# Recommender forward pass: embedding lookup, feature interaction and top MLP

A Trainium2 kernel in raw Bass, and a series of changes to it. Each change is traced through the code, then its result is given.

The kernel handles a batch of 2048 in eight groups of 256. Nine small embedding tables stay in SBUF: the vector engine compares group numbers in `ids_b` with row numbers to build one-hot planes, `pick_rows` multiplies them on the tensor engine with the tables split into three bf16 parts, and `keep_rows` masks and sums the places into `e`. The other fields are fetched into `e` by indirect DMAs from the GpSimd queue. The scalar engine spreads `e` and empties PSUM, the vector engine multiplies windows with `x0`, and the tensor engine contracts the products and runs the top layers. Hand-placed semaphores such as `hot_made`, `rows_picked`, `rows_masked` and `rows_kept` order the engines, and also order dependent instructions on one engine.

## The inputs

The reference program's inputs, by name, type and shape:

~~~text
dense_ctx: float32 [2048, 16]
ids: int32 [2048, 16]
tbl_0: float32 [12500, 16]
tbl_1: float32 [1250, 16]
tbl_2: float32 [1250, 16]
tbl_3: float32 [125000, 16]
tbl_4: float32 [1000, 16]
tbl_5: float32 [1250, 16]
tbl_6: float32 [12500, 16]
tbl_7: float32 [1000, 16]
tbl_8: float32 [12500, 16]
tbl_9: float32 [125000, 16]
tbl_10: float32 [1000, 16]
tbl_11: float32 [12500, 16]
tbl_12: float32 [1250, 16]
tbl_13: float32 [1000, 16]
tbl_14: float32 [125000, 16]
tbl_15: float32 [1000, 16]
r_x0: float32 [2048, 39, 16]
W_top1: float32 [272, 512]
b_top1: float32 [512]
W_top2: float32 [512, 256]
b_top2: float32 [256]
W_top3: float32 [256, 1]
L0_rec_w: float32 [16, 16, 16]
L0_rec_alpha: float32 [624, 16]
L0_rec_hv: float32 [16, 16, 1]
~~~

## The kernel

This version passes the check below. Parts that the changes do not touch are left out, as marked.

~~~python
from contextlib import ExitStack
import concourse.bass as bass
from concourse import mybir
B, F, S, D, K = 2048, 39, 16, 16, 16
P = 128
HB = 256
NH = B // HB
CH = 2 * HB
NCH = B // CH
UNITS = 2 * ((F + 7) // 8)
BT = CH // P
NT = B // P
FT = (F + 7) // 8
HP = D // 2
QH = HP // 2
CW = 8
ZW = 2 * K
H1, H2 = 512, 256
VOCAB = [12500, 1250, 1250, 125000, 1000, 1250, 12500, 1000, 12500, 125000, 1000, 12500, 1250, 1000, 125000, 1000]
TP = 125
HOT = [4, 1, 2, 5, 12, 7, 10, 13, 15]
N_FIRST = 4
KT = {f: VOCAB[f] // TP for f in HOT}
KT_AT = {f: sum(KT[g] for g in HOT[:n]) for n, f in enumerate(HOT)}
KT_ALL = sum(KT.values())
PACKS = [HOT[:N_FIRST], HOT[N_FIRST:]]
TABLE_LOADS = [[(0, 112), (112, TP)], [(0, TP)]]
PACK_K = [sum(KT[f] for f in pack) for pack in PACKS]
G = 2
GROUP = {f: KT[f] // G for f in HOT}
KINDS = [[1, 2, 5, 12], [4, 7, 10, 13, 15]]
PLACES = [GROUP[fs[0]] for fs in KINDS]
assert all(GROUP[f] == PLACES[kind] for kind in range(2) for f in KINDS[kind])
MASK_AT = [0, len(KINDS[0]) * PLACES[0]]
N_MASK = MASK_AT[1] + len(KINDS[1]) * PLACES[1]
N_PLACES = max(PLACES)
ROUND = float(3 << 22)
def runs(fs):
    found, at = [], 0
    while at < len(fs):
        end = at + 1
        while end < len(fs) and (end == at + 1 or fs[end] - fs[end - 1] == fs[at + 1] - fs[at]):
            end += 1
        found.append((at, end - at, fs[at + 1] - fs[at] if end > at + 1 else 1))
        at = end
    return found
FILLS = []
FIRST_FILLS = {}
for _n in range(8):
    _fills = ([((_t,), (slice(0, 3), slice(0, 1))) for _t in range(2)] + [((_t,), (slice(3, 4), slice(1, 5))) for _t in range(2)]
              if _n == 0 else
              [((_t,), (slice(0, 4), slice(1, 4))) for _t in range(2)] + [((0, 1), (slice(0, 0), slice(0, 5, 4)))])
    FIRST_FILLS[_n] = len(FILLS)
    FILLS += [(_n, *fill) for fill in _fills]
FIRST_FILLS[8] = len(FILLS)
UH = FT
UNIT_OF = [0, 1, 4, 2, 3]
FILL_OF = [0, 0, 1, 2, 2]
FILL_STEPS = [[0, 1], [2], [3, 4]]
FILL_BLOCKS = [[0, 1], [4], [2, 3]]
X_TILES = 3
STEP_TILE = [0, 0, 1, 2, 2]
LAST_STEP = [1, 2, 4]
TILE_LOADS = [1, 2, 1]
TILE_ROWS = [32, 16, 32]
TILE_AT = [0, 64, 32]
X_ROWS = sum(TILE_ROWS)
NX = 5
NPROD = 4
Y_TILES, QT = 4, 32
GATHERED = [[[f for f in fs if f not in HOT] for fs in ([0, 1, 2, 3, 4, 5, 6], [13, 14, 15], [7, 8, 9, 10, 11, 12])] for n in range(NH)]
FILL_PACK = [max([p for p, pack in enumerate(PACKS[:2]) for f in pack if f < top]) for top in (7, 16, 16)]
def _windows():
    found = []
    for ft in range(FT):
        fs = range(8 * ft, min(8 * ft + 8, F))
        found.append(next((base, inner) for base in range(S * D) for inner in range(4, 9)
                          if all(0 <= 256 * f // F - (base + 13 * (f % 8 // 2) + inner * (f % 2))
                                 and (256 * f + 255) // F - (base + 13 * (f % 8 // 2) + inner * (f % 2)) < CW
                                 for f in fs)))
    return found
WINDOWS = _windows()
def window_start(f):
    base, inner = WINDOWS[f // 8]
    return base + 13 * (f % 8 // 2) + inner * (f % 2)
EC = max(window_start(f) for f in range(8 * FT)) + CW
assert max(window_start(f) for f in range(16)) + CW <= 7 * D and min(window_start(f) for f in range(32, F)) >= 13 * D
AT_IDENT, AT_H_MASK, AT_K_MASK, AT_ROW = 0, P, 3 * P, 3 * P + K
N_ROW = G + N_PLACES
N_CONSTS = AT_ROW + N_ROW
STEPS = UH * NH
BEFORE = -1
PLANE_STEPS = {1: [1, 1], 2: [4, 5], 3: [7, 8], **{n: [UH * (n - 1) - 4, UH * (n - 1) - 3] for n in range(4, NH)}}
PICK_STEPS = {1: [2, 2, 3], 2: [6, 7, 7], 3: [9, 10, 11], **{n: [UH * (n - 1) - 2, UH * (n - 1) - 1, UH * (n - 1)] for n in range(4, NH)}}
KEEP_STEPS = {1: [2, 3, 3], 2: [7, 8, 8], 3: [10, 11, 12], **{n: [UH * (n - 1) - 1, UH * (n - 1), UH * (n - 1) + 1] for n in range(4, NH)}}
PLANES, PICKS, KEEPS = {}, {}, {}
for _n in range(1, NH):
    for _g in range(G):
        PLANES.setdefault(PLANE_STEPS[_n][_g], []).append((_n, _g))
    for _i in range(3):
        PICKS.setdefault(PICK_STEPS[_n][_i], []).append(FIRST_FILLS[_n] + _i)
        KEEPS.setdefault(KEEP_STEPS[_n][_i], []).append(FIRST_FILLS[_n] + _i)
def planes_by(n):
    return G * (n + 2)
def kept_at(n, p):
    return 2 * p + 2 if n == 0 else FIRST_FILLS[n + 1]
PE_IDS = 4
JOBS = {BEFORE: [("ids", n, j) for n in range(2) for j in range(0, len(HOT), 2)]}
for _n in range(2, PE_IDS):
    for _j in range(0, len(HOT), 2):
        JOBS.setdefault(2 * _n - 3 + _j // 5, []).append(("ids", _n, _j))
FIRST_JOBS = N_FIRST // 2
IDS_JOBS = (len(HOT) + 1) // 2
for _n in range(NH):
    for _t, _job in [(0, ("l1", _n, 0)), (1, ("l1", _n, 1)), (2, ("l2", _n, 0)), (4, ("l2", _n, 1)), (5, ("l3", _n, 0))]:
        JOBS.setdefault(min(UH * (_n + 1) + _t, STEPS), []).append(_job)
for _s in range(UH, STEPS + 1):
    JOBS.get(_s, []).sort(key=lambda job: job[1])
ALL_JOBS = [job for s in sorted(JOBS) for job in JOBS[s]]
JOB_AT = {job: n for n, job in enumerate(ALL_JOBS)}
def last_ids(n):
    return max(JOB_AT[job] for job in JOB_AT if job[:2] == ("ids", n))
IDLE_TURNS = {(0, 1): 4, (0, 2): 10, (1, 0): 10}
CONTRACTS = {2: [0, 1], 3: [2], 4: [3], 5: [4]}
# ... lines 125 to 127 left out
GATHERS_AFTER = [-1, 1, 2]
def x0_loads(tile):
    return sum(TILE_LOADS[was % X_TILES] for was in range(tile % NX, tile + 1, NX))
CB = 8
CW1, CX = H1 // CB, B // CB
def program(nc, t):
    fp32, bf16, fp16, i32 = mybir.dt.float32, mybir.dt.bfloat16, mybir.dt.float16, mybir.dt.int32
    ALU, ACT = mybir.AluOpType, mybir.ActivationFunctionType
    AX = mybir.AxisListType
    ctx = ExitStack()
    with ctx:
        def sb(name, shape, dt):
            return ctx.enter_context(nc.sbuf_tensor(name, shape, dt))
        def sem(name):
            return ctx.enter_context(nc.semaphore(name))
        banks = [ctx.enter_context(nc.psum_tensor(f"bank{n}", [P, 512], fp32)) for n in range(8)]
        win_bank, o_bank, z_bank, t_bank = banks[0:3], banks[3:5], banks[5], banks[6:8]
        consts = sb("consts", [P, N_CONSTS], fp32)
        ident = consts[:, AT_IDENT:AT_IDENT + P]
        h8_mask = consts[:, AT_H_MASK:AT_H_MASK + 2]
        h4_mask = sb("h4_mask", [P, 2], fp32)
        k_mask = consts[:, AT_K_MASK:AT_K_MASK + K]
        alpha = sb("alpha", [P, FT, K], fp32)
        row_of = sb("row_of", [P, N_ROW], fp32)
        id8 = sb("id8", [len(HOT), len(HOT) + 1], fp32)
        ids_q = sb("ids_q", [len(HOT), B], fp32)
        id_q = sb("id_q", [P, NT, len(HOT)], fp32)
        id_r = sb("id_r", [P, NT, len(HOT)], fp32)
        mask = sb("mask", [P, NT, N_MASK], fp32)
        masked = sb("masked", [P, 2, 512], fp32)
        alpha_r = sb("alpha_r", [P, 2, FT, K], fp32)
        alpha_p = sb("alpha_p", [P, FT, 3, 3 * K], bf16)
        w_hv = sb("w_hv", [P, 2, D + 1], fp32)
        v_dk = sb("v_dk", [P, 2, D], fp32)
        v_diag = sb("v_diag", [P, 2, 2 * P], fp32)
        m_w = sb("m_w", [P, UH, 2 * P], fp32)
        table = sb("table", [TP, KT_ALL, D], fp32)
        parts = sb("parts", [TP, 3, KT_ALL, D], bf16)
        ids_all = sb("ids_all", [P, NT, S], i32)
        ids_half = sb("ids_half", [len(HOT), B], fp16)
        pick = sb("pick", [len(HOT), len(HOT)], fp16)
        ids_b = sb("ids_b", [P, 2, len(HOT), HB], fp16)
        onehot = sb("onehot", [TP, 2, G, len(HOT), HB], bf16)
        e = sb("e", [P, NT, EC], fp32)
        e_cols = sb("e_cols", [P, 2, 2, UH * P], fp32)
# ... lines 173 to 199 left out
        in_ids_0 = sem("in_ids_0")
        in_ids_hot = sem("in_ids_hot")
        in_row = sem("in_row")
        in_id8 = sem("in_id8")
        ids_stored = sem("ids_stored")
        in_ids_b = {n: sem(f"in_ids_b_{n}") for n in range(PE_IDS, NH)}
        ids_scaled = sem("ids_scaled")
        place_made = sem("place_made")
        mask_made = sem("mask_made")
        w3_cleared = sem("w3_cleared")
        w3_set = sem("w3_set")
        pick_made = sem("pick_made")
        in_h4 = sem("in_h4")
        in_consts = sem("in_consts")
# ... lines 214 to 249 left out
        N_TOWER_LOADS, N_CTX_LOADS = 2, 4
        block = ctx.enter_context(nc.Block())
        ab_bank = [win_bank[1], win_bank[1], win_bank[2], win_bank[2], win_bank[2]]
        M_SUMS = [([4], win_bank[1]), ([0, 1], z_bank), ([2, 3], win_bank[2])]
        ab_at, in_bank = [0, P, 0, P, 2 * P], [2, 2, 5, 5, 5]
        def fill_at(n, j):
            return 3 * n + j
        def parts_of(p, n):
            return parts[:, n, KT_AT[PACKS[p][0]]:KT_AT[PACKS[p][0]] + PACK_K[p], :]
        ids_rows = t["ids_half"].rearrange("s b -> (s b)")[0:len(HOT) * B].rearrange("(n f b) -> n f b", n=NH, b=HB)
        @block.sync
        def _(sp):
            def load_x0(tile):
                n, j = divmod(tile, X_TILES)
                row = n * X_ROWS + TILE_AT[j]
                if tile >= NX:
                    was_n, was_j = divmod(tile - NX, X_TILES)
                    sp.wait_ge(prod_made, was_n * UH + LAST_STEP[was_j] + 1)
                loads = TILE_LOADS[j]
                for i in range(loads):
                    sp.dma_start(x0[i:P:loads, tile % NX, :], t["x0"][row:row + TILE_ROWS[j], :].unsqueeze(1).to_broadcast(
                        [TILE_ROWS[j], P // (TILE_ROWS[j] * loads), HP * HB])).then_inc(in_x0[tile % NX], 16)
            def load_table(p):
                for f in PACKS[p]:
                    rows = t[f"tbl_{f}"].rearrange("(r k) d -> r (k d)", r=TP)
                    for lo, hi in TABLE_LOADS[p]:
                        sp.dma_start(table[lo:hi, KT_AT[f]:KT_AT[f] + KT[f], :].rearrange("r k d -> r (k d)"), rows[lo:hi, :]
                                     ).then_inc(in_table[p], 16)
            def load_ids(n):
                sp.wait_ge(hot_made, planes_by(n - 2))
                sp.dma_start(ids_b[:, n % 2, :, :].rearrange("p f b -> p (f b)"), ids_rows[n].rearrange("f b -> (f b)").unsqueeze(0)
                             .to_broadcast([P, len(HOT) * HB])).then_inc(in_ids_b[n], 16)
            def load_ctx():
                rows = t["w1_ctx"].rearrange("(r a) c -> r a c", a=CB)
                for at in (0, 32):
                    sp.dma_start(ctx_x[at:at + D, :].rearrange("r (a c) -> r a c", a=CB), rows[:, :, CW1:]).then_inc(in_ctx, 16)
                    sp.dma_start(ctx_w[at:at + D, :].rearrange("r (a c) -> r a c", a=CB), rows[:, :, 0:CW1]).then_inc(in_ctx, 16)
            def store_y(n):
                sp.wait_ge(t_emptied, JOB_AT["l3", n, 0] + 1)
                sp.dma_start(t["out"][n].rearrange("(q b) -> q b", q=Y_TILES), y_rows[0:P:QT, n % 2, :]).then_inc(y_stored[n % 2], 16)
            ids = t["ids"].rearrange("(t p) f -> p t f", p=P)
            sp.dma_start(ids_all[:, 0:2, :], ids[:, 0:2, :]).then_inc(in_ids_0, 16)
            load_table(0)
            sp.dma_start(consts[:], t["consts"]).then_inc(in_consts, 16)
            sp.dma_start(w_hv[:], t["w_hv"].rearrange("(a p) h -> p a h", p=P)).then_inc(in_w_hv, 16)
            load_table(1)
            load_x0(0)
            sp.dma_start(ids_all[:, 2:, :], ids[:, 2:, :]).then_inc(in_ids, 16)
            sp.dma_start(h4_mask[:], t["consts"][0:P:2, AT_H_MASK:AT_H_MASK + 2].unsqueeze(0).to_broadcast([2, P // 2, 2])).then_inc(in_h4, 16)
            sp.wait_ge(gathered[0][0], 16 * 2 * len(GATHERED[0][0]))
            load_x0(1)
# ... lines 301 to 325 left out
        def _(pool):
            pool.wait_ge(in_ids_0, 16)
            for n in range(NH):
                if n == 1:
                    pool.wait_ge(in_ids, 16)
                for j in range(3):
                    if UH * (n - 1) + GATHERS_AFTER[j] > 0:
                        pool.wait_ge(prod_made, UH * (n - 1) + GATHERS_AFTER[j])
                    for f in GATHERED[n][j]:
                        for tile in range(2 * n, 2 * n + 2):
                            nc.gpsimd.indirect_dma_start(
                                out=e[:, tile, f * D:(f + 1) * D], out_offset=None, in_=t[f"tbl_{f}"][:, :],
                                in_offset=bass.IndirectOffsetOnAxis(ap=ids_all[:, tile, f:f + 1], axis=0)
                            ).then_inc(gathered[n][j], 16)
        @block.vector
        def _(dve):
            def make_plane(n, g, pack=None):
                lo, hi = (0, len(HOT)) if pack is None else (N_FIRST * pack, N_FIRST if pack == 0 else len(HOT))
                if g == 0 and n >= PE_IDS:
                    dve.wait_ge(in_ids_b[n], 16)
                elif g == 0:
                    dve.wait_ge(t_emptied, FIRST_JOBS if pack == 0 else last_ids(n) + 1)
                if g == 0 and n >= 2:
                    dve.wait_ge(rows_picked, FIRST_FILLS[n - 1])
                nc.vector.tensor_scalar(onehot[:, n % 2, g, lo:hi, :], ids_b[0:TP, n % 2, lo:hi, :],
                                        row_of[0:TP, g:g + 1], None, ALU.is_equal).then_inc(hot_made, 1)
            def keep_rows(i):
                n, tiles, kinds = FILLS[i]
                lo, nt = 2 * n + tiles[0], len(tiles)
                dve.wait_ge(rows_picked, i + 1)
                if i in (0, FIRST_FILLS[1]):
                    dve.wait_ge(mask_made, 1 if i == 0 else 2)
                if i >= 2:
                    dve.wait_ge(rows_kept, i - 1)
                at = 0
                for kind, cut in enumerate(kinds):
                    m, fs = PLACES[kind], KINDS[kind][cut]
                    if len(fs) == 0:
                        continue
                    step = cut.step or 1
                    size = len(fs) * m * D
                    for tile in range(nt):
                        cols = slice(at * nt + tile * size, at * nt + (tile + 1) * size)
                        on = bass.AP(mask, (lo + tile) * N_MASK + MASK_AT[kind] + cut.start * m, [[NT * N_MASK, P], [step * m, len(fs)], [1, m], [0, D]])
                        made = nc.vector.tensor_tensor(masked[:, i % 2, cols].rearrange("p (f m d) -> p f m d", m=m, d=D),
                                                       o_bank[i % 2][:, cols].rearrange("p (f m d) -> p f m d", m=m, d=D), on, ALU.mult)
                    at += size
                made.then_inc(rows_masked, 1)
                dve.wait_ge(rows_masked, i + 1)
                at = 0
                for kind, cut in enumerate(kinds):
                    m, fs = PLACES[kind], KINDS[kind][cut]
                    for first, number, apart in runs(fs):
                        src = bass.AP(masked, i % 2 * 512 + at * nt + first * m * D, [[2 * 512, P], [len(fs) * m * D, nt], [m * D, number], [1, D], [D, m]])
                        dst = bass.AP(e, lo * EC + fs[first] * D, [[NT * EC, P], [EC, nt], [apart * D, number], [1, D]])
                        if nt == 1:
                            src = bass.AP(masked, i % 2 * 512 + at + first * m * D, [[2 * 512, P], [m * D, number], [1, D], [D, m]])
                            dst = bass.AP(e, lo * EC + fs[first] * D, [[NT * EC, P], [apart * D, number], [1, D]])
                        made = nc.vector.tensor_reduce(dst, src, AX.X, ALU.add)
                    at += len(fs) * m * D
                made.then_inc(rows_kept, 1)
            def split_off(p, n):
                ks = slice(KT_AT[PACKS[p][0]], KT_AT[PACKS[p][0]] + PACK_K[p])
                dve.wait_ge(table_split, 3 * p + n + 1)
                nc.vector.tensor_tensor(rests[p][n], table[:, ks, :] if n == 0 else rests[p][0], parts_of(p, n),
                                        ALU.subtract).then_inc(table_left, 1)
            def group_ids(at, lo, hi):
                nc.vector.tensor_scalar(ids_q[:, lo:hi], ids_hot[:, lo:hi], id8[:, len(HOT):len(HOT) + 1], -0.45, ALU.mult, ALU.add).then_inc(ids_scaled, 1)
                dve.wait_ge(ids_scaled, at + 1)
                nc.vector.tensor_scalar(ids_half[:, lo:hi], ids_q[:, lo:hi], ROUND, -ROUND, ALU.add, ALU.add).then_inc(ids_cast, 1)
            def make_mask(at, lo, hi):
                every = [(m, KINDS[kind], first, number, apart, sum(map(len, KINDS[:kind]))) for kind, m in enumerate(PLACES)
                         for first, number, apart in runs(KINDS[kind])]
                for m, fs, first, number, apart, col in every:
                    ids = ids_all[:, lo:hi, fs[first]:fs[first] + (number - 1) * apart + 1:apart]
                    made = nc.vector.tensor_scalar(id_q[:, lo:hi, col + first:col + first + number], ids, 1.0 / m, -0.45, ALU.mult, ALU.add)
                made.then_inc(place_made, 1)
                dve.wait_ge(place_made, 3 * at + 1)
                nc.vector.tensor_scalar(id_r[:, lo:hi, :], id_q[:, lo:hi, :], ROUND, -ROUND, ALU.add, ALU.add).then_inc(place_made, 1)
                dve.wait_ge(place_made, 3 * at + 2)
                for m, fs, first, number, apart, col in every:
                    ids = ids_all[:, lo:hi, fs[first]:fs[first] + (number - 1) * apart + 1:apart]
                    cols = slice(col + first, col + first + number)
                    made = nc.vector.scalar_tensor_tensor(id_q[:, lo:hi, cols], id_r[:, lo:hi, cols], -float(m), ids, ALU.mult, ALU.add)
                made.then_inc(place_made, 1)
                dve.wait_ge(place_made, 3 * at + 3)
                for kind, m in enumerate(PLACES):
                    nf = len(KINDS[kind])
                    col = kind * len(KINDS[0])
                    made = nc.vector.tensor_tensor(
                        mask[:, lo:hi, MASK_AT[kind]:MASK_AT[kind] + nf * m].rearrange("p t (f m) -> p t f m", m=m),
                        id_q[:, lo:hi, col:col + nf].unsqueeze(3).to_broadcast([P, hi - lo, nf, m]),
                        row_of[:, G:G + m].unsqueeze(1).unsqueeze(1).to_broadcast([P, hi - lo, nf, m]), ALU.is_equal)
                made.then_inc(mask_made, 1)
            nc.vector.memset(zeros[:], 0.0).then_inc(zeros_set, 1)
            nc.vector.memset(warm[:], 0.0).then_inc(warm_set, 1)
            nc.vector.memset(e[:, :, S * D:], 0.0).then_inc(padded, 1)
            nc.vector.memset(w3_col[:], 0.0).then_inc(w3_cleared, 1)
            nc.vector.memset(alpha_p[:], 0.0).then_inc(alpha_cleared, 1)
            dve.wait_ge(in_id8, 16)
            nc.vector.tensor_copy(pick[:], id8[:, 0:len(HOT)]).then_inc(pick_made, 1)
            dve.wait_ge(in_ids_hot, 16)
            group_ids(0, 0, HB)
            group_ids(1, HB, B)
            dve.wait_ge(in_alpha, 16)
            dve.wait_ge(alpha_cleared, 1)
            for n in range(3):
                src = alpha[:] if n == 0 else alpha_r[:, n - 1, :, :]
                if n > 0:
                    dve.wait_ge(alpha_rest, n)
                nc.vector.tensor_copy(alpha_p[:, :, n, K:2 * K], src).then_inc(alpha_split, 1)
                if n < 2:
                    dve.wait_ge(alpha_split, n + 1)
                    nc.vector.tensor_tensor(alpha_r[:, n, :, :], src, alpha_p[:, :, n, K:2 * K], ALU.subtract).then_inc(alpha_rest, 1)
            dve.wait_ge(in_row, 16)
            for g in range(G):
                make_plane(0, g, 0)
            split_off(0, 0)
            dve.wait_ge(in_ids_0, 16)
            make_mask(0, 0, 2)
            split_off(0, 1)
            for g in range(G):
                make_plane(0, g, 1)
            dve.wait_ge(in_consts, 16)
            dve.wait_ge(v_made, 1)
            for a in range(2):
                made = nc.vector.tensor_tensor(
                    v_diag[:, a, :].rearrange("p (g k h) -> p g k h", g=HP, k=K),
                    v_dk[:, a, :].rearrange("p (g h) -> p g h", g=HP).unsqueeze(2).to_broadcast([P, HP, K, 2]),
                    k_mask.unsqueeze(1).unsqueeze(3).to_broadcast([P, HP, K, 2]), ALU.mult)
            made.then_inc(v_spread, 1)
            keep_rows(0)
# ... lines 458 to 462 left out
            def multiply(s):
# ... lines 464 to 476 left out
                nc.vector.tensor_tensor(
                    prod[:, s % NPROD, :].rearrange("p (q b) -> p q b", q=HP), x0[:, tile % NX, :].rearrange("p (q b) -> p q b", q=HP),
                    win_bank[j][:, at:at + HB].unsqueeze(1).to_broadcast([P, HP, HB]), ALU.mult).then_inc(prod_made, 1)
            for s in range(STEPS):
                multiply(s)
# ... lines 482 to 488 left out
                if s == 4:
                    dve.wait_ge(in_b_w3, 16)
                    dve.wait_ge(w3_cleared, 1)
                    nc.vector.tensor_copy(w3_col[:, :, 0:1], w3.unsqueeze(2)).then_inc(w3_set, 1)
        @block.scalar
        def _(act):
            def empty(job):
                kind, n, m = job
                src = t_bank[JOB_AT[job] % 2]
                act.wait_ge(t_filled, JOB_AT[job] + 1)
                if kind == "ids":
                    if n >= 2 and m == 0:
                        act.wait_ge(hot_made, planes_by(n - 2))
                    hi = min(m + 2, len(HOT))
                    made = nc.scalar.copy(ids_b[0:TP, n % 2, m:hi, :].rearrange("p f b -> p (f b)"), src[0:TP, 0:(hi - m) * HB])
# ... lines 504 to 509 left out
                else:
                    if n >= 2:
                        act.wait_ge(y_stored[n % 2], 16 * (n // 2))
                    made = nc.scalar.copy(y_rows[:, n % 2, :], src[:, 0:HB // Y_TILES])
                made.then_inc(t_emptied, 1)
            def spread_e(n, j):
                act.wait_ge(rows_kept, kept_at(n, FILL_PACK[j]))
                for i in range(j + 1):
                    act.wait_ge(gathered[n][i], 16 * 2 * len(GATHERED[n][i]))
                if n >= 2:
                    act.wait_ge(win_turned, fill_at(n - 2, j) + 1)
                if n == 0 and j == 1:
                    act.wait_ge(padded, 1)
                for ft in FILL_BLOCKS[j]:
                    base, inner = WINDOWS[ft]
# ... lines 525 to 530 left out
            def keep_ab(ft):
                act.wait_ge(ab_summed, in_bank[ft])
                if ft == 0:
                    act.wait_ge(ids_cast, 2)
                src = ab_bank[ft][:, ab_at[ft]:ab_at[ft] + P].rearrange("p (s m c) -> p s m c", s=2, c=CW)
                for a in range(2):
                    made = nc.scalar.copy(ab_t[:, :, ft * P:(ft + 1) * P].rearrange("p s (m h c) -> p s m h c", h=2, c=CW)[:, a],
                                          src[:, a].unsqueeze(2).to_broadcast([P, 8, 2, CW]))
                made.then_inc(ab_t_kept, 1)
            def keep_part(p, n):
                if n == 0:
                    act.wait_ge(in_table[p], 16 * len(TABLE_LOADS[p]) * len(PACKS[p]))
                    left = table[:, KT_AT[PACKS[p][0]]:KT_AT[PACKS[p][0]] + PACK_K[p], :]
                else:
                    act.wait_ge(table_left, 2 * p + n)
                    left = rests[p][n - 1]
                nc.scalar.copy(parts_of(p, n), left).then_inc(table_split, 1)
            def keep_z(n):
                act.wait_ge(z_summed, UH * (n + 1))
                nc.scalar.copy(z_t[:, n % 2, :, :].rearrange("p a c -> p (a c)"), z_bank[:]).then_inc(z_kept, 1)
            def cut_m(n, mask):
                units, bank = M_SUMS[n]
                act.wait_ge(m_summed, n + 1)
                for h in range(2):
                    made = nc.scalar.activation(
                        m_w[:, units[0]:units[-1] + 1, :].rearrange("p u (a h) -> p (u a) h", h=2)[:, :, h],
                        bank[:, 0:len(units) * 2 * P].rearrange("p (a h) -> p a h", h=2)[:, :, h], ACT.Copy, scale=mask[:, h:h + 1])
                made.then_inc(m_kept, 1)
            act.dma_start(ids_hot, t["ids_t"][0:len(HOT), :]).then_inc(in_ids_hot, 16)
            act.dma_start(id8[:], t["field_rows"]).then_inc(in_id8, 16)
            act.dma_start(row_of[:], t["consts"][:, AT_ROW:AT_ROW + N_ROW]).then_inc(in_row, 16)
            act.dma_start(alpha[:], t["alpha"].rearrange("(g p) k -> p g k", p=P)).then_inc(in_alpha, 16)
            act.wait_ge(warm_set, 1)
            nc.scalar.activation(warm[:, 1:2], warm[:, 0:1], ACT.Identity)
            act.dma_start(windows_c[:, 0:2], t["windows_c"][:, 0:2].bitcast(bf16)).then_inc(in_win[0], 16)
            act.dma_start(windows_c[:, 2:], t["windows_c"][:, 2:].bitcast(bf16)).then_inc(in_win[1], 16)
            for job in JOBS[BEFORE][:FIRST_JOBS]:
                empty(job)
# ... lines 569 to 572 left out
            empty(JOBS[BEFORE][IDS_JOBS - 1])
            act.wait_ge(in_w_hv, 16)
            for a in range(2):
                made = nc.scalar.activation(v_dk[:, a, :], w_hv[:, a, 0:D], ACT.Copy, scale=w_hv[:, a, D:D + 1])
# ... lines 577 to 582 left out
            keep_part(1, 1)
            act.wait_ge(in_consts, 16)
            act.wait_ge(in_h4, 16)
            cut_m(0, h8_mask)
            empty(JOBS[BEFORE][IDS_JOBS])
# ... lines 588 to 594 left out
            for s in range(STEPS):
# ... lines 596 to 606 left out
                if s == UH:
                    act.wait_ge(in_b_w3, 16)
                for job in jobs:
                    empty(job)
# ... lines 611 to 615 left out
        def _(pe):
            def fill_t(job):
# ... lines 618 to 620 left out
                if at >= 2:
                    pe.wait_ge(t_emptied, at if kind == "l1" and m == 0 else at - 1)
                if kind == "ids":
                    pe.wait_ge(ids_cast, 1 if n == 0 else 2)
                    for f in range(m, min(m + 2, len(HOT))):
                        made = nc.tensor.matmul(out[0:TP, (f - m) * HB:(f - m + 1) * HB], pick[:, f:f + 1].to_broadcast([len(HOT), TP]),
# ... lines 627 to 640 left out
                elif kind == "l2":
                    for k in (0, 2, 1, 3):
                        if m == 0:
                            pe.wait_ge(t_emptied, JOB_AT["l1", n, k % 2] + 1)
                        made = nc.tensor.matmul(out[:, 0:HB], w2[:, k, m * P:(m + 1) * P], h1[:, k, :], start=k == 0, stop=k == 3)
                else:
                    yw = HB // Y_TILES
                    if n == 0:
                        pe.wait_ge(w3_set, 1)
                    for k in range(H2 // P):
                        pe.wait_ge(t_emptied, JOB_AT["l2", n, k] + 1)
                        for q in range(Y_TILES):
                            made = nc.tensor.matmul(out[q * QT:(q + 1) * QT, 0:yw], w3_col[:, k, :], h2[:, k, q * yw:(q + 1) * yw],
                                                    start=k == 0, stop=k == H2 // P - 1)
                made.then_inc(t_filled, 1)
            def pick_rows(i):
                n, tiles, kinds = FILLS[i]
                if n == 0:
                    pe.wait_ge(hot_made, G if i < 2 else 2 * G)
                else:
                    pe.wait_ge(hot_made, planes_by(n))
                if i >= 2:
                    pe.wait_ge(rows_masked, i - 1)
                at, first = 0, True
                for kind, cut in enumerate(kinds):
                    m, fs = PLACES[kind], KINDS[kind][cut]
                    for tile in tiles:
                        for f in fs:
                            for g in range(G):
                                for part in range(3):
                                    made = nc.tensor.matmul(o_bank[i % 2][:, at:at + m * D], onehot[:, n % 2, g, HOT.index(f), tile * P:(tile + 1) * P],
                                                            parts[:, part, KT_AT[f] + g * m:KT_AT[f] + (g + 1) * m, :], start=first,
                                                            stop=g == G - 1 and part == 2, skip_group_check=True)
                                    first = False
                            at += m * D
                made.then_inc(rows_picked, 1)
            def turn_windows(n, j):
                if n == 0 and j > 0:
                    pe.wait_ge(m_kept, 1 if j == 1 else 3)
                if n > 0:
                    pe.wait_ge(prod_made, UH * (n - 1) + FILL_STEPS[j][-1] + 1)
# ... lines 682 to 693 left out
            def contract(s):
# ... lines 695 to 697 left out
                if n == 0 and g in (0, 3):
                    pe.wait_ge(m_kept, 2 if g == 0 else 3)
                pe.wait_ge(prod_made, s + 1)
                for hp in range(HP):
# ... lines 702 to 706 left out
            def sum_ab(ft):
                for part in range(3):
                    for odd in range(2):
                        for q in range(QH):
                            made = nc.tensor.matmul(
                                ab_bank[ft][q * 2 * K:(q + 1) * 2 * K, ab_at[ft]:ab_at[ft] + P],
                                alpha_p[:, ft, part, (1 - odd) * K:(3 - odd) * K], windows_c[:, ft, 2 * q + odd, :],
                                start=part == 0 and odd == 0 and ab_at[ft] == 0, stop=part == 2 and odd == 1, skip_group_check=True)
                made.then_inc(ab_summed, 1)
            def sum_m(n):
                units, bank = M_SUMS[n]
                for i, g in enumerate(units):
                    for a in range(2):
                        if g < 4:
                            w = ab_t[:, a, g // 2 * 2 * P + g % 2:(g // 2 + 1) * 2 * P:2]
                        else:
                            w = ab_t[:, a, 4 * P:]
                        made = nc.tensor.matmul(bank[:, i * 2 * P:(i + 1) * 2 * P], w, v_diag[:, a, :], start=a == 0, stop=a == 1)
                made.then_inc(m_summed, 1)
            pe.wait_ge(zeros_set, 1)
            for _ in range(6):
                nc.tensor.matmul(win_bank[0][:], zeros[:, 0:P], zeros[:], start=True, stop=True)
            pe.wait_ge(pick_made, 1)
            for job in JOBS[BEFORE][:IDS_JOBS]:
                fill_t(job)
# ... lines 732 to 799 left out
def _constants():
    import numpy as np
    part = np.arange(P)
    windows_c = np.zeros((P, FT, D // 2, 2, 8, CW), np.uint16)
    for f in range(F):
        for g in range(256):
            j, d = divmod(g, D)
            windows_c[(f % 8) * 16 + j, f // 8, d // 2, d % 2, f % 8, (256 * f + g) // F - window_start(f)] = 0x3F80
    h_mask = ((part[:, None] // CW) % 2 == np.arange(2 * P)[None, :] % 2).astype(np.float32)
    k_mask = (part[:, None] % K == np.arange(K)[None, :]).astype(np.float32)
    rows = G * part[:, None] + np.arange(G)
    places = np.broadcast_to(np.arange(N_PLACES), (P, N_PLACES))
    return {"windows_c": windows_c.reshape(P, FT, D // 2, P),
            "field_rows": np.concatenate([np.eye(len(HOT)), [[1.0 / GROUP[f]] for f in HOT]], axis=1).astype(np.float32),
            "consts": np.concatenate([np.eye(P, dtype=np.float32), h_mask, k_mask, rows, places], axis=1, dtype=np.float32)}
def kernel(**inputs):
    import numpy as np
    import concourse.bacc as bacc
    from concourse.bass_utils import run_bass_kernel_spmd
    a = {name: np.asarray(value) for name, value in inputs.items()}
    w1 = a["W_top1"]
    x0 = np.concatenate([a["r_x0"], np.zeros((B, 8 * FT - F, D), np.float32)], axis=1)
    x0 = x0.reshape(2 * NCH, HB, FT, 8, HP, 2).transpose(0, 2, 3, 5, 4, 1)
    arrays = _constants()
    arrays.update({f"tbl_{f}": a[f"tbl_{f}"] for f in range(S)})
    arrays.update({
        "ids": a["ids"], "ids_t": a["ids"].T[HOT + [f for f in range(S) if f not in HOT]],
        "x0": x0.reshape(NCH * UNITS * 2 * CW, HP * HB),
        "alpha": np.concatenate([a["L0_rec_alpha"], np.zeros((P * FT - S * F, K), np.float32)]),
        "w_hv": np.concatenate([a["L0_rec_w"].transpose(2, 0, 1), a["L0_rec_hv"].transpose(1, 0, 2)], axis=2)
                .reshape(D // 2, 2, K, D + 1).transpose(1, 0, 2, 3).reshape(D * K, D + 1),
        "w1_z": w1[0:K * D].reshape(K, HP, 2, H1).transpose(1, 0, 2, 3).reshape(K * D, H1),
        "w1_ctx": np.concatenate([w1[K * D:].reshape(P, CW1), a["dense_ctx"].T.reshape(P, CX)], axis=1), "w2": a["W_top2"],
        "b_w3": np.concatenate([a["b_top1"].reshape(H1 // P, P), a["b_top2"].reshape(H2 // P, P),
                                a["W_top3"].reshape(H2 // P, P)]).T,
    })
    arrays = {f"{name}_dram": np.ascontiguousarray(value) for name, value in arrays.items()}
    nc = bacc.Bacc("TRN2", target_bir_lowering=False, num_devices=1)
    t = {name.removesuffix("_dram"): nc.dram_tensor(name, value.shape, mybir.dt.from_np(value.dtype), kind="ExternalInput").ap()
         for name, value in arrays.items()}
    t["ids_half"] = nc.dram_tensor("ids_half_dram", (S, B), mybir.dt.float16).ap()
    t["w1_ctx_parts"] = nc.dram_tensor("w1_ctx_parts_dram", (3, D, CB, CW1 + CX), mybir.dt.bfloat16).ap()
    out = nc.dram_tensor("out_dram", (B, 1), mybir.dt.float32, kind="ExternalOutput").ap()
    t["out"] = out.rearrange("(c b) o -> c (b o)", c=2 * NCH)
    program(nc, t)
    return run_bass_kernel_spmd(nc, [arrays], core_ids=[0]).results[0]["out_dram"]
~~~

## The check

Each version is built for the chip and then run in the instruction-level simulator with its race detector on. The run must end, and the outputs must be finite and agree with the reference within bounds. A version can fail by a data race (a PSUM bank conflict among them), a semaphore race, a deadlock, NaN or inf, wrong values, a read of memory that it has not written, or a refusal by the build. The simulator fills memory that was never written with NaN and refuses most reads of bytes that still belong to an earlier tile.

## Change 1, to the kernel above

~~~diff
--- before.py
+++ after.py
@@ -348,7 +348,7 @@
                 if g == 0 and n >= 2:
                     dve.wait_ge(rows_picked, FIRST_FILLS[n - 1])
                 nc.vector.tensor_scalar(onehot[:, n % 2, g, lo:hi, :], ids_b[0:TP, n % 2, lo:hi, :],
-                                        row_of[0:TP, g:g + 1], None, ALU.is_equal).then_inc(hot_made, 1)
+                                        row_of[0:TP, 0:1], float(g), ALU.subtract, ALU.is_equal).then_inc(hot_made, 1)
             def keep_rows(i):
                 n, tiles, kinds = FILLS[i]
                 lo, nt = 2 * n + tiles[0], len(tiles)
~~~

The change makes `make_plane` build each `onehot` plane by subtracting column 0 of `row_of` from `ids_b` and comparing the difference with `float(g)`, instead of comparing `ids_b` with column `g`. Two things are to be checked: whether `ids_b` minus `row_of[0:TP, 0:1]` equals `g` exactly where `ids_b` equals `G * part + g`, and whether the difference is exact for every value that `ids_b` holds.

`_constants` sets `rows = G * part[:, None] + np.arange(G)`, so with `G = 2` column 0 of `row_of` holds 2r on partition r. `dve.wait_ge(in_row, 16)` stands before the first `make_plane`, and `row_of[0:TP, 0:1]` supplies one value on each of partitions 0 to 124. The instruction now forms `ids_b` - 2r and compares it with 0.0 or 1.0. That difference is g precisely where `ids_b` is 2r + g, so the condition is the same one, provided the subtraction does not round.

`ids_b` carries the numbers that `group_ids` makes: 1250 ids in groups of 5, or 1000 ids in groups of 4, both giving 0 to 249, which fp16 holds exactly. The subtrahend runs from 0 to 248, so differences lie between -248 and 249. The Trainium skill's page "VectorE: DVE Perf Modes" gives fp32 compute with integers exact below 2^24. Every difference is therefore exact, each plane gets the same zeros and ones, and `hot_made` still rises once per call.

Verdict: it passes the check.

Result: the version passed the check.

## Change 2, to the kernel above

~~~diff
--- before.py
+++ after.py
@@ -47,9 +47,9 @@
 FILLS = []
 FIRST_FILLS = {}
 for _n in range(8):
-    _fills = ([((_t,), (slice(0, 3), slice(0, 1))) for _t in range(2)] + [((_t,), (slice(3, 4), slice(1, 5))) for _t in range(2)]
+    _fills = ([((_t,), (slice(0, 3), slice(0, 1)), _t == 1) for _t in range(2)] + [((_t,), (slice(3, 4), slice(1, 5)), _t == 1) for _t in range(2)]
               if _n == 0 else
-              [((_t,), (slice(0, 4), slice(1, 4))) for _t in range(2)] + [((0, 1), (slice(0, 0), slice(0, 5, 4)))])
+              [((_t,), (slice(0, 4), slice(1, 4)), False) for _t in range(2)] + [((0, 1), (slice(0, 0), slice(0, 5, 4)), True)])
     FIRST_FILLS[_n] = len(FILLS)
     FILLS += [(_n, *fill) for fill in _fills]
 FIRST_FILLS[8] = len(FILLS)
@@ -103,7 +103,7 @@
 def planes_by(n):
     return G * (n + 2)
 def kept_at(n, p):
-    return 2 * p + 2 if n == 0 else FIRST_FILLS[n + 1]
+    return p + 1 if n == 0 else n + 2
 PE_IDS = 4
 JOBS = {BEFORE: [("ids", n, j) for n in range(2) for j in range(0, len(HOT), 2)]}
 for _n in range(2, PE_IDS):
@@ -154,7 +154,7 @@
         id_q = sb("id_q", [P, NT, len(HOT)], fp32)
         id_r = sb("id_r", [P, NT, len(HOT)], fp32)
         mask = sb("mask", [P, NT, N_MASK], fp32)
-        masked = sb("masked", [P, 2, 512], fp32)
+        masked = sb("masked", [P, 512], fp32)
         alpha_r = sb("alpha_r", [P, 2, FT, K], fp32)
         alpha_p = sb("alpha_p", [P, FT, 3, 3 * K], bf16)
         w_hv = sb("w_hv", [P, 2, D + 1], fp32)
@@ -350,13 +350,11 @@
                 nc.vector.tensor_scalar(onehot[:, n % 2, g, lo:hi, :], ids_b[0:TP, n % 2, lo:hi, :],
                                         row_of[0:TP, g:g + 1], None, ALU.is_equal).then_inc(hot_made, 1)
             def keep_rows(i):
-                n, tiles, kinds = FILLS[i]
+                n, tiles, kinds, last = FILLS[i]
                 lo, nt = 2 * n + tiles[0], len(tiles)
                 dve.wait_ge(rows_picked, i + 1)
                 if i in (0, FIRST_FILLS[1]):
                     dve.wait_ge(mask_made, 1 if i == 0 else 2)
-                if i >= 2:
-                    dve.wait_ge(rows_kept, i - 1)
                 at = 0
                 for kind, cut in enumerate(kinds):
                     m, fs = PLACES[kind], KINDS[kind][cut]
@@ -367,7 +365,7 @@
                     for tile in range(nt):
                         cols = slice(at * nt + tile * size, at * nt + (tile + 1) * size)
                         on = bass.AP(mask, (lo + tile) * N_MASK + MASK_AT[kind] + cut.start * m, [[NT * N_MASK, P], [step * m, len(fs)], [1, m], [0, D]])
-                        made = nc.vector.tensor_tensor(masked[:, i % 2, cols].rearrange("p (f m d) -> p f m d", m=m, d=D),
+                        made = nc.vector.tensor_tensor(masked[:, cols].rearrange("p (f m d) -> p f m d", m=m, d=D),
                                                        o_bank[i % 2][:, cols].rearrange("p (f m d) -> p f m d", m=m, d=D), on, ALU.mult)
                     at += size
                 made.then_inc(rows_masked, 1)
@@ -376,14 +374,15 @@
                 for kind, cut in enumerate(kinds):
                     m, fs = PLACES[kind], KINDS[kind][cut]
                     for first, number, apart in runs(fs):
-                        src = bass.AP(masked, i % 2 * 512 + at * nt + first * m * D, [[2 * 512, P], [len(fs) * m * D, nt], [m * D, number], [1, D], [D, m]])
+                        src = bass.AP(masked, at * nt + first * m * D, [[512, P], [len(fs) * m * D, nt], [m * D, number], [1, D], [D, m]])
                         dst = bass.AP(e, lo * EC + fs[first] * D, [[NT * EC, P], [EC, nt], [apart * D, number], [1, D]])
                         if nt == 1:
-                            src = bass.AP(masked, i % 2 * 512 + at + first * m * D, [[2 * 512, P], [m * D, number], [1, D], [D, m]])
+                            src = bass.AP(masked, at + first * m * D, [[512, P], [m * D, number], [1, D], [D, m]])
                             dst = bass.AP(e, lo * EC + fs[first] * D, [[NT * EC, P], [apart * D, number], [1, D]])
                         made = nc.vector.tensor_reduce(dst, src, AX.X, ALU.add)
                     at += len(fs) * m * D
-                made.then_inc(rows_kept, 1)
+                if last:
+                    made.then_inc(rows_kept, 1)
             def split_off(p, n):
                 ks = slice(KT_AT[PACKS[p][0]], KT_AT[PACKS[p][0]] + PACK_K[p])
                 dve.wait_ge(table_split, 3 * p + n + 1)
@@ -654,7 +653,7 @@
                                                     start=k == 0, stop=k == H2 // P - 1)
                 made.then_inc(t_filled, 1)
             def pick_rows(i):
-                n, tiles, kinds = FILLS[i]
+                n, tiles, kinds, _ = FILLS[i]
                 if n == 0:
                     pe.wait_ge(hot_made, G if i < 2 else 2 * G)
                 else:
~~~

The change reduces `masked` to one buffer, removes the wait on `rows_kept` inside `keep_rows`, and increments `rows_kept` only on fills marked last. Two things are to be checked: whether the multiply of each `keep_rows` writes `masked` only after the preceding call's `tensor_reduce` instructions have read it, and whether each count from `kept_at` implies that every fill `spread_e` needs is in `e`.

`FILLS[0]` takes fields 1, 2, 5 and 4 of tile 0. Its multiplies fill columns 0 to 303 of `masked` and raise `rows_masked`; after the wait on that count, the first `tensor_reduce` reads columns 0 to 159 for fields 1 and 2. The fill's flag `_t == 1` is False, so its reduces increment no semaphore.

For fill 1, `keep_rows` waits only for `rows_picked` at 2 before its first multiply writes columns 0 to 239 of the same buffer. `pick_rows(1)` raises that count after waiting for `hot_made` at `G`; its wait on `rows_masked` applies from fill 2 on. Nothing in that chain follows the reduce. The Trainium skill's page "VectorE: DVE Perf Modes" says the drain between operations is not a data-visibility fence, so queue position does not replace a wait. The write is unordered against the read of `masked`.

At the second place, the flagged fills 1 and 3 give counts 1 and 2, and each later group adds one, matching `p + 1` and `n + 2`. The counts agree; the shared buffer decides.

Verdict: it fails with a data race.

Result: the version failed with a data race.

~~~text
RaceCondition: Single-core race (core 0)
WRITE(masked) without proper synchronization with prior op READ(masked) which is DVE instruction #37, but this WRITE is only synchronized with DVE instructions through #36.
Prior Instruction I-584 : DVE TensorReduce wait:S[rows_masked]>=1 out=[dt.float32@e_set+16:[[4208, 128], [1, 32]]] in=[dt.float32@masked_set:[[512, 128], [80, 2], [1, 16], [16, 5]]] op=AluOpType.add axis=AxisListType.X 
Current Instruction I-588 : DVE TensorTensor wait:S[rows_picked]>=2 out=[dt.float32@masked_set:[[512, 128], [1, 240]]] in=[dt.float32@bank4_set:[[512, 128], [1, 240]], dt.float32@mask_set+40:[[640, 128], [1, 15], [0, 16]]] op=AluOpType.mult 
~~~

## Change 3, on top of change 1

~~~diff
--- before.py
+++ after.py
@@ -30,10 +30,12 @@
 GROUP = {f: KT[f] // G for f in HOT}
 KINDS = [[1, 2, 5, 12], [4, 7, 10, 13, 15]]
 PLACES = [GROUP[fs[0]] for fs in KINDS]
-assert all(GROUP[f] == PLACES[kind] for kind in range(2) for f in KINDS[kind])
+OF_KIND = slice(HOT.index(KINDS[0][0]), HOT.index(KINDS[0][-1]) + 1)
+assert HOT[OF_KIND] == KINDS[0] and all(GROUP[f] == PLACES[kind] for kind in range(2) for f in KINDS[kind])
 MASK_AT = [0, len(KINDS[0]) * PLACES[0]]
 N_MASK = MASK_AT[1] + len(KINDS[1]) * PLACES[1]
 N_PLACES = max(PLACES)
+SIZES = [(0, len(HOT), -G), (0, len(HOT), -1)]
 ROUND = float(3 << 22)
 def runs(fs):
     found, at = [], 0
@@ -86,8 +88,7 @@
 EC = max(window_start(f) for f in range(8 * FT)) + CW
 assert max(window_start(f) for f in range(16)) + CW <= 7 * D and min(window_start(f) for f in range(32, F)) >= 13 * D
 AT_IDENT, AT_H_MASK, AT_K_MASK, AT_ROW = 0, P, 3 * P, 3 * P + K
-N_ROW = G + N_PLACES
-N_CONSTS = AT_ROW + N_ROW
+N_CONSTS = AT_ROW + len(SIZES)
 STEPS = UH * NH
 BEFORE = -1
 PLANE_STEPS = {1: [1, 1], 2: [4, 5], 3: [7, 8], **{n: [UH * (n - 1) - 4, UH * (n - 1) - 3] for n in range(4, NH)}}
@@ -148,8 +149,11 @@
         h4_mask = sb("h4_mask", [P, 2], fp32)
         k_mask = consts[:, AT_K_MASK:AT_K_MASK + K]
         alpha = sb("alpha", [P, FT, K], fp32)
-        row_of = sb("row_of", [P, N_ROW], fp32)
-        id8 = sb("id8", [len(HOT), len(HOT) + 1], fp32)
+        row_of = sb("row_of", [P, len(SIZES)], fp32)
+        id8 = sb("id8", [len(HOT), len(HOT)], fp32)
+        of_kind = sb("of_kind", [len(HOT), 1], fp32)
+        inverse = sb("inverse", [len(HOT), 1], fp32)
+        places = sb("places", [P, N_PLACES], fp32)
         ids_q = sb("ids_q", [len(HOT), B], fp32)
         id_q = sb("id_q", [P, NT, len(HOT)], fp32)
         id_r = sb("id_r", [P, NT, len(HOT)], fp32)
@@ -203,6 +207,8 @@
         in_id8 = sem("in_id8")
         ids_stored = sem("ids_stored")
         in_ids_b = {n: sem(f"in_ids_b_{n}") for n in range(PE_IDS, NH)}
+        kind_set = sem("kind_set")
+        places_set = sem("places_set")
         ids_scaled = sem("ids_scaled")
         place_made = sem("place_made")
         mask_made = sem("mask_made")
@@ -390,7 +396,7 @@
                 nc.vector.tensor_tensor(rests[p][n], table[:, ks, :] if n == 0 else rests[p][0], parts_of(p, n),
                                         ALU.subtract).then_inc(table_left, 1)
             def group_ids(at, lo, hi):
-                nc.vector.tensor_scalar(ids_q[:, lo:hi], ids_hot[:, lo:hi], id8[:, len(HOT):len(HOT) + 1], -0.45, ALU.mult, ALU.add).then_inc(ids_scaled, 1)
+                nc.vector.tensor_scalar(ids_q[:, lo:hi], ids_hot[:, lo:hi], inverse[:], -0.45, ALU.mult, ALU.add).then_inc(ids_scaled, 1)
                 dve.wait_ge(ids_scaled, at + 1)
                 nc.vector.tensor_scalar(ids_half[:, lo:hi], ids_q[:, lo:hi], ROUND, -ROUND, ALU.add, ALU.add).then_inc(ids_cast, 1)
             def make_mask(at, lo, hi):
@@ -415,7 +421,7 @@
                     made = nc.vector.tensor_tensor(
                         mask[:, lo:hi, MASK_AT[kind]:MASK_AT[kind] + nf * m].rearrange("p t (f m) -> p t f m", m=m),
                         id_q[:, lo:hi, col:col + nf].unsqueeze(3).to_broadcast([P, hi - lo, nf, m]),
-                        row_of[:, G:G + m].unsqueeze(1).unsqueeze(1).to_broadcast([P, hi - lo, nf, m]), ALU.is_equal)
+                        places[:, 0:m].unsqueeze(1).unsqueeze(1).to_broadcast([P, hi - lo, nf, m]), ALU.is_equal)
                 made.then_inc(mask_made, 1)
             nc.vector.memset(zeros[:], 0.0).then_inc(zeros_set, 1)
             nc.vector.memset(warm[:], 0.0).then_inc(warm_set, 1)
@@ -423,7 +429,14 @@
             nc.vector.memset(w3_col[:], 0.0).then_inc(w3_cleared, 1)
             nc.vector.memset(alpha_p[:], 0.0).then_inc(alpha_cleared, 1)
             dve.wait_ge(in_id8, 16)
-            nc.vector.tensor_copy(pick[:], id8[:, 0:len(HOT)]).then_inc(pick_made, 1)
+            nc.vector.tensor_copy(pick[:], id8[:]).then_inc(pick_made, 1)
+            nc.vector.tensor_reduce(of_kind[:], id8[:, OF_KIND], AX.X, ALU.add).then_inc(kind_set, 1)
+            dve.wait_ge(kind_set, 1)
+            nc.vector.tensor_scalar(inverse[:], of_kind[:], 1.0 / PLACES[0] - 1.0 / PLACES[1], 1.0 / PLACES[1], ALU.mult, ALU.add).then_inc(kind_set, 1)
+            for place in range(N_PLACES):
+                made = nc.vector.memset(places[:, place:place + 1], float(place))
+            made.then_inc(places_set, 1)
+            dve.wait_ge(kind_set, 2)
             dve.wait_ge(in_ids_hot, 16)
             group_ids(0, 0, HB)
             group_ids(1, HB, B)
@@ -442,6 +455,7 @@
                 make_plane(0, g, 0)
             split_off(0, 0)
             dve.wait_ge(in_ids_0, 16)
+            dve.wait_ge(places_set, 1)
             make_mask(0, 0, 2)
             split_off(0, 1)
             for g in range(G):
@@ -557,8 +571,8 @@
                         bank[:, 0:len(units) * 2 * P].rearrange("p (a h) -> p a h", h=2)[:, :, h], ACT.Copy, scale=mask[:, h:h + 1])
                 made.then_inc(m_kept, 1)
             act.dma_start(ids_hot, t["ids_t"][0:len(HOT), :]).then_inc(in_ids_hot, 16)
-            act.dma_start(id8[:], t["field_rows"]).then_inc(in_id8, 16)
-            act.dma_start(row_of[:], t["consts"][:, AT_ROW:AT_ROW + N_ROW]).then_inc(in_row, 16)
+            act.dma_start(id8[:], t["consts"][0:len(HOT), 0:len(HOT)]).then_inc(in_id8, 16)
+            act.dma_start(row_of[:], t["consts"][:, AT_ROW:AT_ROW + len(SIZES)]).then_inc(in_row, 16)
             act.dma_start(alpha[:], t["alpha"].rearrange("(g p) k -> p g k", p=P)).then_inc(in_alpha, 16)
             act.wait_ge(warm_set, 1)
             nc.scalar.activation(warm[:, 1:2], warm[:, 0:1], ACT.Identity)
@@ -807,11 +821,9 @@
             windows_c[(f % 8) * 16 + j, f // 8, d // 2, d % 2, f % 8, (256 * f + g) // F - window_start(f)] = 0x3F80
     h_mask = ((part[:, None] // CW) % 2 == np.arange(2 * P)[None, :] % 2).astype(np.float32)
     k_mask = (part[:, None] % K == np.arange(K)[None, :]).astype(np.float32)
-    rows = G * part[:, None] + np.arange(G)
-    places = np.broadcast_to(np.arange(N_PLACES), (P, N_PLACES))
+    first_row = -part[:, None] * np.array([size for _, _, size in SIZES], np.float32)
     return {"windows_c": windows_c.reshape(P, FT, D // 2, P),
-            "field_rows": np.concatenate([np.eye(len(HOT)), [[1.0 / GROUP[f]] for f in HOT]], axis=1).astype(np.float32),
-            "consts": np.concatenate([np.eye(P, dtype=np.float32), h_mask, k_mask, rows, places], axis=1, dtype=np.float32)}
+            "consts": np.concatenate([np.eye(P, dtype=np.float32), h_mask, k_mask, first_row], axis=1, dtype=np.float32)}
 def kernel(**inputs):
     import numpy as np
     import concourse.bacc as bacc
~~~

The change replaces the loaded reciprocals and place numbers with `inverse` and `places`, which the vector engine computes from `id8` and by `memset`, and narrows `row_of` and `id8`. Two things are to be checked: whether `inverse` lies close enough to one over `GROUP` for `group_ids` to round every id correctly, and whether `places_set` at 1 covers all `N_PLACES` memsets before `make_mask` reads `places`.

`HOT[1:5]` is [1, 2, 5, 12], so `OF_KIND` is `slice(1, 5)`. Summing those columns of the 9 by 9 identity gives `of_kind` 1 on rows 1 to 4 and 0 elsewhere. `inverse` is `of_kind` times -0.05 plus 0.25: exactly 0.25 for groups of 4, and 0.2 within 1e-8 for groups of 5. Waits on `kind_set` at 1 and 2 order sum, product and `group_ids`. For ids up to 1249 the error stays below 0.0001. After -0.45 a value lies from 0.45 below to 0.35 above its group number, and with the error at least 0.0499 from a tie, so every id rounds correctly.

Five memsets write `places`; the fifth, for place 4, raises `places_set`, and `dve.wait_ge(places_set, 1)` precedes `make_mask(0, 0, 2)`. The wait on that increment also covers the memsets of columns 0 to 3, which come before the fifth on the same engine. All five columns hold 0 to 4, and `make_plane` still finds 2r in column 0 of `row_of`.

Verdict: it passes the check.

Result: the version passed the check.

## Change 4, on top of change 3

~~~diff
--- before.py
+++ after.py
@@ -354,7 +354,7 @@
                 if g == 0 and n >= 2:
                     dve.wait_ge(rows_picked, FIRST_FILLS[n - 1])
                 nc.vector.tensor_scalar(onehot[:, n % 2, g, lo:hi, :], ids_b[0:TP, n % 2, lo:hi, :],
-                                        row_of[0:TP, 0:1], float(g), ALU.subtract, ALU.is_equal).then_inc(hot_made, 1)
+                                        row_of[0:TP, g:g + 1], None, ALU.is_equal).then_inc(hot_made, 1)
             def keep_rows(i):
                 n, tiles, kinds = FILLS[i]
                 lo, nt = 2 * n + tiles[0], len(tiles)
~~~

The change makes `make_plane` compare `ids_b` directly with column `g` of `row_of`, in place of subtracting column 0 and comparing with `float(g)`. Two things are to be checked: whether column `g` of `row_of`, as `SIZES` and `first_row` fill it, holds `G * part + g` for every `g`, and whether `row_of` has at least `G` columns, all loaded when `in_row` reaches 16.

`SIZES` is `[(0, len(HOT), -G), (0, len(HOT), -1)]`, and `first_row` multiplies `-part[:, None]` by the third entries, -2 and -1. On partition r, column 0 of `row_of` is 2r and column 1 is r. Plane 0 compares with 2r, as it must. Plane 1 needs 2r + 1 but compares with r, and those two are equal on no partition.

Take id 5 of field 1: its group number is 1, which belongs to partition 0, plane 1. The comparison now sets partition 1 instead, so `pick_rows` fetches table row 1 * 10 + 5 = 15 in place of row 5. Id 0 matches both planes on partition 0, so row 5 is added to row 0. An odd group number above 124 matches no partition and gives zeros.

At the second place, `row_of` has `len(SIZES)` = 2 columns, equal to `G`. One DMA loads both, and `dve.wait_ge(in_row, 16)` takes its full increment before the first `make_plane`. The read is in bounds and ordered; the contents are wrong, so wrong embedding rows reach `e` and the output.

Verdict: it gives wrong values.

Result: the version gave wrong values.

~~~text
output 0 (2048, 1): relative error 8.834e-01 (under 2e-2 is asked for); farthest at (455, 0): 1.8271305561065674 for -0.8411585688591003
~~~
